# A change to a kernel

A Trainium2 kernel in Tile for eight cores. Each change is traced through the code before it is run; then its result is given, and at the end why.

## The reference

~~~python
import numpy as np
import jax
import jax.numpy as jnp
def _softmax(x, axis=-1):
    return jax.nn.softmax(x, axis=axis)
def _gelu(x):
    return jax.nn.gelu(x, approximate=True)
def _silu(x):
    return jax.nn.silu(x)
def _sigmoid(x):
    return jax.nn.sigmoid(x)
def _layernorm(x, axis=-1, eps=1e-05):
    m = jnp.mean(x, axis=axis, keepdims=True)
    v = jnp.var(x, axis=axis, keepdims=True)
    return (x - m) / jnp.sqrt(v + eps)
def _scatter_add(tgt, idx, src, axis=0):
    return tgt.at[idx].add(src)
def _segment_sum(src, seg, n):
    return jax.ops.segment_sum(src, seg, n)
kernel_name = 'mk_cond_resid_d2_seqx_r8_08b205'
def setup_float32(seed: int=0):
    np.random.seed(seed)
    _w = jnp.asarray
    def _rec_inputs():
        import jax
        import jax.numpy as jnp
        _rk = jax.random.key(0)
        x = -0.0003929 + 0.9999 * jax.random.normal(jax.random.fold_in(_rk, 1), (128, 32, 256), jnp.float32)
        _lenS = 32 - jax.random.randint(jax.random.fold_in(_rk, 7), (128,), 0, max(1, 32 // 4) + 1, jnp.int32)
        _lenS2 = 32 - jax.random.randint(jax.random.fold_in(_rk, 8), (128,), 0, max(1, 32 // 4) + 1, jnp.int32)
        cond_2048 = 0.00782532 + 1.00527 * jax.random.normal(jax.random.fold_in(_rk, 11), (128, 256), jnp.float32)
        return (x, cond_2048)
    x, cond_2048 = _rec_inputs()
    def _L0_cond_setup():
        import jax, jax.numpy as jnp
        import numpy as np
        HEADS = 16
        EPS = 1e-06
        def _rms_norm(x, g):
            xf = x.astype(jnp.float32)
            y = xf * jax.lax.rsqrt(jnp.mean(xf * xf, axis=-1, keepdims=True) + EPS)
            return y.astype(x.dtype) * g
        key = jax.random.key(0)
        ks = jax.random.split(key, 6)
        b, n, dim, emb_dim = (4, 256, 256, 256)
        d_head = dim // HEADS
        return {'x': jax.random.normal(ks[0], (b, n, dim), jnp.float32), 'emb': jax.random.normal(ks[1], (b, 1, emb_dim), jnp.float32), 'W_emb': jax.random.normal(ks[2], (emb_dim, 2 * dim), jnp.float32) * emb_dim ** (-0.5), 'b_emb': jnp.zeros((2 * dim,), jnp.float32), 'g_norm': jnp.ones((dim,), jnp.float32), 'W_qkv': jax.random.normal(ks[3], (dim, 3 * dim), jnp.float32) * dim ** (-0.5), 'g_q': jnp.ones((d_head,), jnp.float32), 'g_k': jnp.ones((d_head,), jnp.float32), 'W_out': jax.random.normal(ks[4], (dim, dim), jnp.float32) * dim ** (-0.5)}
    _L0_cond_all = _L0_cond_setup()
    _L0_cond_in = {k: v for k, v in _L0_cond_all.items() if k in ('W_emb', 'b_emb', 'g_norm', 'W_qkv', 'g_q', 'g_k', 'W_out')}
    del _L0_cond_all
    def _L1_cond_setup():
        import jax, jax.numpy as jnp
        import numpy as np
        B, T, D = (16, 128, 256)
        key = jax.random.key(0)
        k0, k1, k2, k3 = jax.random.split(key, 4)
        scale = 1.0 / np.sqrt(D)
        return {'initial_state': jax.random.normal(k0, (B, D), jnp.float32), 'inputs': jax.random.normal(k1, (B, T, D), jnp.float32), 'W_ih': jax.random.normal(k2, (D, 3 * D), jnp.float32) * scale, 'W_hh': jax.random.normal(k3, (D, 3 * D), jnp.float32) * scale, 'b_ih': jnp.zeros((3 * D,), jnp.float32), 'b_hh': jnp.zeros((3 * D,), jnp.float32)}
    _L1_cond_all = _L1_cond_setup()
    _L1_cond_in = {k: v for k, v in _L1_cond_all.items() if k in ('W_ih', 'W_hh', 'b_ih', 'b_hh')}
    del _L1_cond_all
    return {'x': x, 'cond_2048': cond_2048, 'L0_cond_W_emb': _L0_cond_in['W_emb'], 'L0_cond_b_emb': _L0_cond_in['b_emb'], 'L0_cond_g_norm': _L0_cond_in['g_norm'], 'L0_cond_W_qkv': _L0_cond_in['W_qkv'], 'L0_cond_g_q': _L0_cond_in['g_q'], 'L0_cond_g_k': _L0_cond_in['g_k'], 'L0_cond_W_out': _L0_cond_in['W_out'], 'L1_cond_W_ih': _L1_cond_in['W_ih'], 'L1_cond_W_hh': _L1_cond_in['W_hh'], 'L1_cond_b_ih': _L1_cond_in['b_ih'], 'L1_cond_b_hh': _L1_cond_in['b_hh']}
def reference_float32(x, cond_2048, L0_cond_W_emb, L0_cond_b_emb, L0_cond_g_norm, L0_cond_W_qkv, L0_cond_g_q, L0_cond_g_k, L0_cond_W_out, L1_cond_W_ih, L1_cond_W_hh, L1_cond_b_ih, L1_cond_b_hh):
    import jax
    import jax.numpy as jnp
    def _L0_cond_ref(x, emb, W_emb, b_emb, g_norm, W_qkv, g_q, g_k, W_out):
        import jax, jax.numpy as jnp
        import numpy as np
        HEADS = 16
        EPS = 1e-06
        def _rms_norm(x, g):
            xf = x.astype(jnp.float32)
            y = xf * jax.lax.rsqrt(jnp.mean(xf * xf, axis=-1, keepdims=True) + EPS)
            return y.astype(x.dtype) * g
        b, n, dim = x.shape
        h = HEADS
        d = dim // h
        scale_shift = emb @ W_emb + b_emb
        scale, shift = jnp.split(scale_shift, 2, axis=-1)
        xn = _rms_norm(x, g_norm) * (1.0 + scale) + shift
        qkv = xn @ W_qkv
        qkv = qkv.reshape(b, n, 3, h, d)
        q, k, v = jnp.moveaxis(qkv, 2, 0)
        q = jnp.swapaxes(q, 1, 2)
        k = jnp.swapaxes(k, 1, 2)
        v = jnp.swapaxes(v, 1, 2)
        q = _rms_norm(q, g_q)
        k = _rms_norm(k, g_k)
        logits = jnp.einsum('bhqd,bhkd->bhqk', q, k) * d ** (-0.5)
        attn = jax.nn.softmax(logits, axis=-1)
        o = jnp.einsum('bhqk,bhkd->bhqd', attn, v)
        o = jnp.swapaxes(o, 1, 2).reshape(b, n, dim)
        return o + o @ W_out
    def _L1_cond_ref(initial_state, inputs, W_ih, W_hh, b_ih, b_hh):
        import jax, jax.numpy as jnp
        import numpy as np
        B, T, D = (16, 128, 256)
        def cell(h, x):
            gi = x @ W_ih + b_ih
            gh = h @ W_hh + b_hh
            i_r, i_z, i_n = jnp.split(gi, 3, axis=-1)
            h_r, h_z, h_n = jnp.split(gh, 3, axis=-1)
            r = jax.nn.sigmoid(i_r + h_r)
            z = jax.nn.sigmoid(i_z + h_z)
            n = jnp.tanh(i_n + r * h_n)
            h_new = (1.0 - z) * n + z * h
            return (h_new, h_new)
        xs = jnp.swapaxes(inputs, 0, 1)
        _, hs = jax.lax.scan(cell, initial_state, xs)
        return jnp.swapaxes(hs, 0, 1)
    x = x + _L0_cond_ref(x, cond_2048[:, None, :], L0_cond_W_emb, L0_cond_b_emb, L0_cond_g_norm, L0_cond_W_qkv, L0_cond_g_q, L0_cond_g_k, L0_cond_W_out)
    x = x + _L1_cond_ref(cond_2048, x, L1_cond_W_ih, L1_cond_W_hh, L1_cond_b_ih, L1_cond_b_hh)
    return x
_drawn_inputs = setup_float32
def setup_float32(seed=0):
    import zlib
    import numpy as np
    out = dict(_drawn_inputs(seed))
    spreads = {'L0_cond_b_emb': (0.0, 0.1),
     'L0_cond_g_norm': (1.0, 0.2),
     'L0_cond_g_q': (1.0, 0.2),
     'L0_cond_g_k': (1.0, 0.2),
     'L1_cond_b_ih': (0.0, 0.318),
     'L1_cond_b_hh': (0.0, 0.46)}
    factors = {}
    for name, (base, spread) in spreads.items():
        noise = np.random.default_rng([zlib.crc32(name.encode()), seed]).standard_normal(out[name].shape)
        drawn = base * np.exp(spread * noise) if base else spread * noise
        out[name] = jnp.asarray(drawn.astype(out[name].dtype))
    for name, factor in factors.items():
        out[name] = (out[name] * factor).astype(out[name].dtype)
    return out
def setup_inputs():
    return {k: jnp.asarray(v).astype(jnp.bfloat16) for k, v in setup_float32(0).items()}
def reference(**inputs):
    out = reference_float32(**{k: v.astype(jnp.float32) for k, v in inputs.items()})
    return jax.tree.map(lambda v: v.astype(jnp.bfloat16), out)
~~~

## The kernel

This version passes the check below.

~~~python
import concourse.bass as bass
import concourse.tile as tile
from concourse import mybir
from concourse.masks import make_identity
BF = mybir.dt.bfloat16
F32 = mybir.dt.float32
AF = mybir.ActivationFunctionType
OP = mybir.AluOpType
ET = mybir.EngineType
AX = mybir.AxisListType
def input_shard_spec():
    sh = ("core_a", "core_b", "hbm")
    return {"x": (sh, None, None), "cond_2048": (sh, None)}
class Plan:
    HOP = {"P": 0.25, "A": 0.17, "D": 0.15, "L": 0.15, "X": 0.0}
    def __init__(self):
        self.ops, self.lastw, self.readers, self.pebank, self.bankrd, self.bonus = [], {}, {}, {}, {}, 0.0
    def at(self, name, t):
        self.op("X", 0.0, None, w=[name], start=t)
    def op(self, eng, dur, fn, r=(), w=(), b=(), start=0.0):
        i = len(self.ops)
        deps = set()
        for x in r:
            deps.add(self.lastw[x])
            self.readers.setdefault(x, set()).add(i)
        for x in w:
            deps |= self.readers.pop(x, set())
            if x in self.lastw:
                deps.add(self.lastw[x])
            self.lastw[x] = i
        for x in b:
            if x in self.pebank:
                deps.add(self.pebank[x])
            if eng == "P":
                deps |= self.bankrd.pop(x, set())
                self.pebank[x] = i
            else:
                self.bankrd.setdefault(x, set()).add(i)
        deps.discard(i)
        self.ops.append((eng, dur, fn, deps, tuple(b), start, self.bonus))
    def run(self, warm):
        n = len(self.ops)
        succ = [[] for _ in range(n)]
        for i, o in enumerate(self.ops):
            for d in o[3]:
                succ[d].append(i)
        tail = [0.0] * n
        for i in reversed(range(n)):
            o = self.ops[i]
            tail[i] = o[1] + max([tail[k] + (0.12 if self.ops[k][0] == o[0] and o[0] != "P" else 0.0 if self.ops[k][0] == o[0] else self.HOP[o[0]]) for k in succ[i]], default=0.0)
        tail = [tail[i] + self.ops[i][6] for i in range(n)]
        free, end = {}, [None] * n
        pe_end, rd_end = {}, {}
        left = [len(o[3]) for o in self.ops]
        ready = [i for i in range(n) if not left[i]]
        order = []
        while ready:
            best = None
            for i in ready:
                eng, dur, fn, deps, b, start, _ = self.ops[i]
                t = start
                for d in deps:
                    e2 = self.ops[d][0]
                    t = max(t, end[d] + (self.HOP[e2] if e2 != eng else 0.0 if eng == "P" else 0.12))
                for x in b:
                    t = max(t, (rd_end if eng == "P" else pe_end).get(x, 0.0) + 0.1)
                f = free.get(eng, 0.0) if eng != "X" else 0.0
                t0 = max(t, f)
                key = (t0, -tail[i])
                if best is None or t0 < best[0] - 1e-9 or (t0 <= best[0] + 1e-9 and -tail[i] < best[1]):
                    best = (t0, -tail[i], i)
            t0, _, i = best
            eng = self.ops[i][0]
            cand = i
            for k in ready:
                if self.ops[k][0] != eng or k == i:
                    continue
                o = self.ops[k]
                t = max(o[5], free.get(eng, 0.0))
                for d in o[3]:
                    e2 = self.ops[d][0]
                    t = max(t, end[d] + (self.HOP[e2] if e2 != eng else 0.0 if eng == "P" else 0.12))
                for x in o[4]:
                    t = max(t, (rd_end if eng == "P" else pe_end).get(x, 0.0) + 0.1)
                if t < t0 + 0.5 * self.ops[i][1] and tail[k] > tail[cand] and tail[k] - tail[i] > t - t0:
                    cand, tc_ = k, t
            if cand != i:
                i, t0 = cand, tc_
            eng, dur, fn, deps, b, start, _ = self.ops[i]
            if eng == "P" and t0 - free.get("P", t0) > 0.2:
                warm(free["P"], t0 - free["P"])
            end[i] = t0 + dur
            if eng != "X":
                free[eng] = end[i]
            for x in b:
                m = pe_end if eng == "P" else rd_end
                m[x] = max(m.get(x, 0.0), end[i] + (0.15 if eng == "P" else 0.0))
            if fn:
                fn()
            ready.remove(i)
            for k in succ[i]:
                left[k] -= 1
                if not left[k]:
                    ready.append(k)
def kernel(tc, ins, outs):
    nc = tc.nc
    out = outs[0]
    V_, A_, P_, T_ = nc.vector, nc.scalar, nc.gpsimd, nc.tensor
    def row(ap, n):
        return ap.rearrange("(o n) -> o n", o=1)
    def mm(o, l, r, start, stop=True):
        return T_.matmul(o, lhsT=l, rhs=r, start=start, stop=stop, skip_group_check=True)
    with tc.sbuf_pool(name="sb", bufs=1) as sb, tc.psum_pool(name="ps", bufs=1) as psp, \
            tc.manual_schedule(engines={ET.PE, ET.Activation, ET.DVE, ET.Pool}):
        PS = psp.tile([128, 8, 512], F32, name="PS")
        x_sb = sb.tile([128, 4, 256], BF, name="x_sb")
        cond = sb.tile([16, 256], BF, name="cond")
        wemb = sb.tile([128, 2, 512], BF, name="wemb")
        wqkv = sb.tile([128, 2, 768], BF, name="wqkv")
        wout = sb.tile([128, 2, 256], BF, name="wout")
        wih = sb.tile([128, 2, 768], BF, name="wih")
        whh = sb.tile([128, 2, 768], BF, name="whh")
        bemb = sb.tile([1, 512], BF, name="bemb")
        gn = sb.tile([1, 256], BF, name="gn")
        gqk = sb.tile([1, 2, 16], BF, name="gqk")
        ones = sb.tile([128, 512], BF, name="ones")
        V_.memset(ones[:], 1.0)
        bias2 = sb.tile([128, 768], BF, name="bias2")
        V_.memset(bias2[:], 0.0)
        xin = ins["x"][:, :, :].rearrange("(j g) t c -> (g t) j c", j=4)
        kp = lambda n: ins[n][:, :].rearrange("(k p) n -> p k n", p=128)
        nc.sync.dma_start(out=x_sb[:, 0:2], in_=xin[:, 0:2])
        nc.scalar.dma_start(out=x_sb[:, 2:4], in_=xin[:, 2:4])
        A_.preload_act_table_set("natural_log_exp_and_others")
        nc.sync.dma_start(out=cond[:], in_=ins["cond_2048"][:, :])
        nc.sync.dma_start(out=wemb[:], in_=kp("L0_cond_W_emb"))
        nc.sync.dma_start(out=wqkv[:], in_=kp("L0_cond_W_qkv"))
        ident = sb.tile([128, 128], BF, name="ident")
        make_identity(nc, ident[:])
        P_.dma_start(out=bemb[:], in_=row(ins["L0_cond_b_emb"][:], 512))
        P_.dma_start(out=gn[:], in_=row(ins["L0_cond_g_norm"][:], 256))
        mask8 = sb.tile([128, 8], BF, name="mask8")
        P_.memset(mask8[:], 1.0)
        P_.affine_select(out=mask8[:], in_=mask8[:], pattern=[[-16, 8]], compare_op=OP.is_ge, fill=0.0, base=0, channel_multiplier=1)
        P_.affine_select(out=mask8[:], in_=mask8[:], pattern=[[16, 8]], compare_op=OP.is_ge, fill=0.0, base=15, channel_multiplier=-1)
        P_.dma_start(out=gqk[:, 0], in_=row(ins["L0_cond_g_q"][:], 16))
        P_.dma_start(out=gqk[:, 1], in_=row(ins["L0_cond_g_k"][:], 16))
        P_.dma_start(out=bias2[0:1, :], in_=row(ins["L1_cond_b_ih"][:], 768))
        P_.dma_start(out=bias2[1:2, :], in_=row(ins["L1_cond_b_hh"][:], 768))
        wo = ins["L0_cond_W_out"][:, :].rearrange("(a k s d) n -> k s a d n", a=4, k=2, s=2)
        for k in range(2):
            for s in range(2):
                nc.sync.dma_start(out=wout[64 * s:64 * s + 64, k], in_=wo[k, s])
        nc.sync.dma_start(out=wih[:], in_=kp("L1_cond_W_ih"))
        nc.sync.dma_start(out=whh[:], in_=kp("L1_cond_W_hh"))
        eps = sb.tile([128, 1], F32, name="eps")
        V_.memset(eps[:], 1e-6)
        selc = sb.tile([2, 3], BF, name="selc")
        V_.memset(selc[:], 0.5)
        V_.memset(selc[:, 0:1], 1.0)
        V_.memset(selc[0:1, 1:2], 1.0)
        V_.memset(selc[0:1, 2:3], 0.0)
        seln = sb.tile([128, 128], BF, name="seln")
        V_.memset(seln[:], 0.0)
        V_.memset(seln[0:2], 0.5)
        V_.memset(seln[0:1], 1.0)
        bl = sb.tile([128, 2, 4, 32], BF, name="bl")
        V_.memset(bl[:], 0.0)
        trz = sb.tile([128, 32, 2], F32, name="trz")
        P_.memset(trz[:], 0.0)
        def warm(n, cols=128):
            for _ in range(n):
                mm(PS[:, 7, 512 - cols:512], ones[:, 0:128], ones[:, 0:cols], False)
        mm(PS[:, 7, :], ones[:, 0:128], ones[:], True)
        warm(4, 512)
        identh = sb.tile([128, 128], BF, name="identh")
        ident2 = sb.tile([128, 128], BF, name="ident2")
        ident4 = sb.tile([128, 128], BF, name="ident4")
        E32 = sb.tile([128, 2, 128], BF, name="E32")
        mc = sb.tile([128, 4], F32, name="mc")
        osum = sb.tile([128, 4, 16], BF, name="osum")
        perm = sb.tile([128, 2, 256], BF, name="perm")
        wa = sb.tile([128, 2, 768], BF, name="wa")
        G = sb.tile([128, 2, 16], BF, name="G")
        SH = sb.tile([128, 2, 128], BF, name="SH")
        condT = sb.tile([128, 2, 16], BF, name="condT")
        kcol = sb.tile([128, 1], F32, name="kcol")
        cols = sb.tile([128, 4], F32, name="cols")
        gqx = sb.tile([1, 2, 8, 16], BF, name="gqx")
        S = sb.tile([128, 2, 33, 16], BF, name="S")
        Bm = [sb.tile([128, 2, 16], BF, name=f"Bm{i}") for i in range(2)]
        Am = [sb.tile([128, 2, 16], BF, name=f"Am{i}") for i in range(2)]
        tz = [sb.tile([128, 32], F32, name=f"tz{i}") for i in range(2)]
        xr = sb.tile([128, 2, 2, 256], BF, name="xr")
        lns = sb.tile([128, 256], F32, name="lns")
        rsb = sb.tile([128, 256], F32, name="rsb")
        mask64 = sb.tile([128, 8, 8], BF, name="mask64")
        xf = sb.tile([128, 2, 2, 256], BF, name="xf")
        oneh = sb.tile([128, 16, 32], BF, name="oneh")
        SHW = sb.tile([128, 512], BF, name="SHW")
        vc = sb.tile([128, 16, 64], BF, name="vc")
        vbd = sb.tile([128, 64, 4, 16], BF, name="vbd")
        qbd = [sb.tile([128, 2, 16, 8, 8], BF, name=f"qbd{i}") for i in range(4)]
        kqs = [sb.tile([128, 2, 256], BF, name=f"kqs{i}") for i in range(4)]
        qn = [sb.tile([128, 2, 256], BF, name=f"qn{i}") for i in range(2)]
        sq = [sb.tile([128, 2, 256], BF, name=f"sq{i}") for i in range(4)]
        kh = [sb.tile([128, 512], BF, name=f"kh{i}") for i in range(2)]
        lnr = [sb.tile([128, 256], F32, name=f"lnr{i}") for i in range(4)]
        rT = [sb.tile([128, 256], BF, name=f"rT{i}") for i in range(4)]
        ssq = sb.tile([128, 4], F32, name="ssq")
        rr = sb.tile([128, 4], F32, name="rr")
        junk = [sb.tile([128, 256], BF, name=f"junk{i}") for i in range(4)]
        dg = [sb.tile([128, 128], BF, name=f"dg{i}") for i in range(4)]
        pes = [sb.tile([128, 16, 32], BF, name=f"pe{i}") for i in range(4)]
        pts = [sb.tile([128, 16, 32], BF, name=f"pt{i}") for i in range(4)]
        oTs = [sb.tile([128, 256], BF, name=f"oT{i}") for i in range(4)]
        sms = [sb.tile([128, 16], F32, name=f"sm{i}") for i in range(4)]
        nms = [sb.tile([128, 16], BF, name=f"nm{i}") for i in range(4)]
        x2T = sb.tile([128, 2, 32, 16], BF, name="x2T")
        bcol = sb.tile([128, 6, 3], F32, name="bcol")
        gir = [sb.tile([128, 8, 2, 16], BF, name=f"gir{i}") for i in range(2)]
        giz = [sb.tile([128, 8, 2, 16], BF, name=f"giz{i}") for i in range(2)]
        gin = [sb.tile([128, 8, 2, 16, 2], BF, name=f"gin{i}") for i in range(2)]
        every = sb.tile([128, 6, 8, 256], BF, name="every")
        stage = sb.tile([128, 6, 256], BF, name="stage")
        V_.memset(SH[:], 0.0)
        pl = Plan()
        phase = [0, 0]
        op = pl.op
        for name, t in (("x", 11.2), ("cond", 11.7), ("wemb", 12.7), ("wqkv", 13.9), ("wout", 14.6), ("wih", 16.1), ("gqk", 14.1), ("bias2", 14.9), ("whh", 17.3)):
            pl.at(name, t)
        pm = PS[:, 3]
        def consts():
            V_.tensor_scalar_mul(identh[:], ident[:], -0.5)
            V_.tensor_scalar_mul(ident2[:], ident[:], 2.0)
            V_.tensor_scalar_mul(ident4[:], ident[:], 4.0)
        def masks():
            V_.tensor_reduce(mc[:], mask8[:].rearrange("p (a s) -> p a s", s=2), op=OP.add, axis=AX.X)
            V_.tensor_copy(osum[:], mc[:].unsqueeze(2).to_broadcast([128, 4, 16]))
            V_.tensor_copy(mask64[:], mask8[:].unsqueeze(2).to_broadcast([128, 8, 8]))
        def bl_of():
            for i in range(2):
                V_.tensor_copy(bl[:, i, :, 8 * i:8 * i + 8], mask8[:].unsqueeze(1).to_broadcast([128, 4, 8]))
        pl.at("mask8", 11.2)
        pl.at("start", 11.0)
        pl.bonus = 3.0
        op("D", 0.16, bl_of, ["mask8"], ["bl"])
        op("D", 0.335, lambda: V_.tensor_copy(oneh[:], ident[:, 0:16].unsqueeze(2).to_broadcast([128, 16, 32])), ["mask8"], ["oneh"])
        op("D", 0.17, lambda: V_.tensor_copy(E32[:].rearrange("p i (h d) -> p (i h) d", d=16), ident[:, 0:16].unsqueeze(2).to_broadcast([128, 16, 16])), ["mask8"], ["E32"])
        op("D", 0.45, masks, ["mask8"], ["masks"])
        pl.bonus = 0.0
        pl.at("pool", 13.4)
        for i in range(4):
            op("DDLL"[i], 0.55 if i < 2 else 0.87, lambda i=i: (V_ if i < 2 else P_).memset(vbd[:, 16 * i:16 * i + 16].rearrange("p n a d -> p (n a d)"), 0.0), ["start" if i < 2 else "pool"], [f"vz{i}"])
        op("D", 0.3, lambda: V_.memset(perm[:], 0.0), ["start"], ["permz"])
        op("D", 0.4, consts, ["mask8"], ["consts"])
        for j in range(4):
            if j % 2 == 0:
                op("A", 0.4, lambda j=j: A_.activation(junk[j][:], x_sb[:, j], AF.Square, accum_out=ssq[:, j:j + 1]), ["x"], [f"ssq{j}"])
            else:
                op("D", 0.335, lambda j=j: V_.scalar_tensor_tensor(junk[j][:], x_sb[:, j], 1.0, x_sb[:, j], OP.mult, OP.mult, accum_out=ssq[:, j:j + 1]), ["x"], [f"ssq{j}"])
        op("A", 0.19, lambda: A_.activation(rr[:], ssq[:], AF.Ln, scale=1.0 / 256, bias=eps[:]), [f"ssq{j}" for j in range(4)], ["rr0"])
        op("A", 0.1, lambda: A_.activation(rr[:], rr[:], AF.Exp, scale=-0.5), ["rr0"], ["rr"])
        def cond_t():
            for k in range(2):
                mm(pm[:, k * 16:k * 16 + 16], cond[:, k * 128:k * 128 + 128], ident[0:16, 0:16], k == 0)
        op("P", 0.06, cond_t, ["cond"], ["pmc"], [3])
        op("D", 0.1, lambda: V_.tensor_copy(condT[:], pm[:, 0:32].rearrange("p (k b) -> p k b", k=2)), ["pmc"], ["condT"], [3])
        def emb():
            for m in range(2):
                mm(pm[:, 128 + m:129 + m], gn[:, m * 128:m * 128 + 128], ones[0:1, 0:1], False)
            for m in range(4):
                mm(pm[:, 64 + m * 16:80 + m * 16], bemb[:, m * 128:m * 128 + 128], ones[0:1, 0:16], False)
            for m in (2, 3, 0, 1):
                for k in range(2):
                    mm(pm[:, 64 + m * 16:80 + m * 16], wemb[:, k, m * 128:m * 128 + 128], condT[:, k], False)
        op("P", 0.4, emb, ["condT", "wemb"], ["pme"], [3])
        for j in range(4):
            pl.bonus = 36.0 - j
            op("D", 0.163, lambda j=j: V_.tensor_scalar_mul(dg[j][:], ident[:], rr[:, j:j + 1]), ["rr"], [f"dg{j}"])
            def xt(j=j):
                h, j2 = j // 2, j % 2
                for k in range(2):
                    mm(PS[:, 4 * h, k * 256 + j2 * 128:k * 256 + j2 * 128 + 128], x_sb[:, j, k * 128:k * 128 + 128], dg[j][:], j2 == 0 and k == 0)
            op("P", 0.12, xt, [f"dg{j}"], [f"xt{j}"], [4 * (j // 2)])
        pl.bonus = 30.0
        op("D", 0.1, lambda: V_.tensor_copy(SH[:, :, 0:16], pm[:, 96:128].rearrange("p (m b) -> p m b", m=2)), ["pme"], ["SH"], [3])
        op("D", 0.067, lambda: V_.tensor_copy(cols[:, 0:2], pm[:, 128:130]), ["pme"], ["cols0"], [3])
        op("D", 0.1, lambda: V_.scalar_tensor_tensor(G[:], pm[:, 64:96].rearrange("p (m b) -> p m b", m=2), 1.0, cols[:, 0:2].unsqueeze(2).to_broadcast([128, 2, 16]), OP.add, OP.mult), ["cols0"], ["G"], [3])
        def bc(a, h):
            return a[:, 8 * h:8 * h + 8].unsqueeze(2).to_broadcast([128, 8, 32])
        tok = lambda a: a.rearrange("p (b t) -> p b t", t=32)
        for c, bank in ((256, 6), (0, 5)):
            def shw(c=c, bank=bank):
                for k in range(2):
                    mm(PS[:, bank, 0:256], SH[:, k], wqkv[:, k, c:c + 256], k == 0)
            op("P", 0.25, shw, ["SH", "wqkv"], [f"pshw{c}"], [bank])
            op("A", 0.27, lambda c=c, bank=bank: A_.copy(SHW[:, c:c + 256], PS[:, bank, 0:256]), [f"pshw{c}"], [f"shw{c}"], [bank])
        for h in range(2):
            pl.bonus = 35.0 - h
            for k in range(2):
                dst = xr[:, k, h]
                op("D", 0.335, lambda h=h, k=k, dst=dst: V_.tensor_tensor(tok(dst), tok(PS[:, 4 * h, k * 256:k * 256 + 256]), bc(G[:, k], h), OP.mult),
                   [f"xt{2 * h}", f"xt{2 * h + 1}", "G"], [f"xm{h}{k}"], [4 * h])
        for h in (1, 0):
            for k in range(2):
                src = xr[:, k, h]
                op("L", 0.567, lambda h=h, k=k, src=src: P_.tensor_tensor(tok(xf[:, k, h]), tok(src), bc(SH[:, k, 0:16], h), OP.add), ["SH", f"xm{h}{k}"], [f"xf{h}{k}"])
        pl.bonus = 30.0
        def gcols():
            V_.tensor_copy(gqx[:], gqk[:].unsqueeze(2).to_broadcast([1, 2, 8, 16]))
        op("D", 0.135, gcols, ["gqk"], ["gqx"])
        def pcols():
            for s in range(2):
                mm(PS[:, 7, 256 + s:257 + s], gqx[:, s].rearrange("o h d -> o (h d)"), ones[0:1, 0:1], s == 0)
        op("P", 0.06, pcols, ["gqx"], ["pcols"], [7])
        def kc():
            V_.tensor_copy(cols[:, 2:4], PS[:, 7, 256:258])
            V_.scalar_tensor_tensor(kcol[:], cols[:, 2:3], 0.25, cols[:, 3:4], OP.mult, OP.mult)
        op("D", 0.26, kc, ["pcols"], ["kcol"], [7])
        GB = (1, 5, 2, 0)
        tile_of = lambda n, f: PS[:, GB[n], f * 256:f * 256 + 256]
        ssb = (PS[:, 3, 0:256], PS[:, 7, 0:256], PS[:, 3, 256:512], PS[:, 1, 0:256])
        flat = lambda a: a.rearrange("p a n -> p (a n)")
        def proj(n):
            for f in range(2):
                c0 = (256 if n < 2 else 0) + f * 128
                m = slice(c0, c0 + 128)
                for k in range(2):
                    st = f == 0 and k == 0
                    if n < 2:
                        mm(tile_of(n, f), wqkv[:, k, m], xr[:, k, n], st)
                    else:
                        mm(tile_of(n, f).rearrange("p (b t) -> p b t", t=16), wqkv[:, k, m], tok(flat((xr if n == 2 else xf)[:, k]))[:, :, 16 * (n - 2):16 * (n - 2) + 16], st)
        def proj_shift(n):
            for f in range(2):
                c0 = (256 if n < 2 else 0) + f * 128
                if n < 2:
                    mm(tile_of(n, f), SHW[:, c0:c0 + 128], flat(oneh[:, 8 * n:8 * n + 8]), False)
                else:
                    mm(tile_of(2, f).rearrange("p (b t) -> p b t", t=16), SHW[:, c0:c0 + 128], oneh[:, :, 0:16], False)
        def p_ss(n):
            for f in range(2):
                mm(ssb[n], flat(bl[:, f]), sq[n][:, f], f == 0)
        def p_rb(n):
            for f in range(2):
                mm(tile_of(n, f), E32[:, f], rT[n][:], f == 0)
        def p_mul(n):
            if n < 2:
                V_.scalar_tensor_tensor(kh[n][:], flat(kqs[n][:]), kcol[:], PS[:, GB[n]], OP.mult, OP.mult)
            else:
                V_.tensor_tensor(flat(qn[n - 2][:]), flat(kqs[n][:]), PS[:, GB[n]], OP.mult)
        def group(n):
            bk, sk = [GB[n]], [(3, 7, 3, 1)[n]]
            srcs = [["xm00", "xm01"], ["xm10", "xm11"], ["xm00", "xm01", "xm10", "xm11"], ["xf00", "xf01", "xf10", "xf11"]][n]
            op("P", 0.55, lambda: proj(n), srcs + ["wqkv"], [f"p{n}"], bk)
            if n < 3:
                op("P", 0.27, lambda: proj_shift(n), [f"p{n}", "oneh", "shw256" if n < 2 else "shw0"], [f"p{n}"], bk)
            op("A", 0.478, lambda: A_.copy(flat(kqs[n][:]), PS[:, GB[n]]), [f"p{n}"], [f"s{n}"], bk)
            if n < 3:
                op("D", 0.335, lambda: V_.tensor_tensor(sq[n][:], kqs[n][:], kqs[n][:], OP.mult), [f"s{n}"], [f"sq{n}"])
            else:
                op("A", 0.478, lambda: A_.activation(flat(sq[n][:]), PS[:, GB[n]], AF.Square), [f"p{n}"], [f"sq{n}"], bk)
            op("P", 0.25, lambda: p_ss(n), [f"sq{n}", "bl"], [f"ss{n}"], sk)
            op("A", 0.358, lambda: A_.activation(lnr[n][:], ssb[n], AF.Ln, scale=1.0 / 16, bias=eps[:]), [f"ss{n}"], [f"ln{n}"], sk)
            op("A", 0.307, lambda: A_.activation(rT[n][:], lnr[n][:], AF.Exp, scale=-0.5), [f"ln{n}"], [f"rT{n}"])
            op("P", 0.25, lambda: p_rb(n), [f"rT{n}", "E32"], [f"rb{n}"], bk)
            if n == 3:
                pl.bonus = 4.0
            op("D", 0.663, lambda: p_mul(n), [f"rb{n}", f"s{n}"] + (["kcol"] if n < 2 else []), [f"n{n}"], bk)
        def v_mm(h, b0):
            for b in range(b0, b0 + 2):
                for a in range(4):
                    for k in range(2):
                        mm(PS[32 * a:32 * a + 32, 4 * h, b * 64:b * 64 + 64], xf[:, k, h, b * 32:b * 32 + 32], wqkv[:, k, 512 + 64 * a:576 + 64 * a], b == 0 and k == 0)
        def v_ev(h):
            A_.copy(vc[:, 8 * h:8 * h + 8].rearrange("p b n -> p (b n)"), PS[:, 4 * h])
        def v_x(h, a):
            rows = slice(32 * a, 32 * a + 32)
            (P_ if a < 2 else V_).tensor_copy(vbd[rows, 32 * h:32 * h + 32, a], vc[rows, 8 * h:8 * h + 8].rearrange("p b (i d) -> p (b i) d", d=16))
        def values(h):
            for b in range(0, 8, 2):
                op("P", 0.3, lambda b=b: v_mm(h, b), [f"xf{h}0", f"xf{h}1", "wqkv"], [f"pv{h}"], [4 * h])
            op("A", 0.478, lambda: v_ev(h), [f"pv{h}"], [f"vc{h}"], [4 * h])
            for a in range(4):
                op("L" if a < 2 else "D", 0.55 if a < 2 else 0.25, lambda a=a: v_x(h, a), [f"vc{h}", f"vz{2 * h}", f"vz{2 * h + 1}"], [f"vbd{h}{a}"])
        def qbd_of(eng, c, f, u):
            src = qn[c // 2][:, f].rearrange("p (b t) -> p b t", t=16)[:, :, 8 * (c % 2):8 * (c % 2) + 8]
            eng.tensor_tensor(qbd[c][:, f, 8 * u:8 * u + 8], src[:, 8 * u:8 * u + 8].unsqueeze(2).to_broadcast([128, 8, 8, 8]),
                              mask64[:].unsqueeze(1).to_broadcast([128, 8, 8, 8]), OP.mult)
        def qbd_l(c, f, u):
            qbd_of(P_, c, f, u)
        Lb = lambda u: PS[:, 3 + u, 0:256]
        bs = lambda u: slice(8 * u, 8 * u + 8)
        bk_ = lambda a: a.rearrange("p (b k) -> p b k", k=32)
        def att_l(c, u, f):
            for b in range(8):
                mm(PS[64 * f:64 * f + 64, 3 + u, b * 32:b * 32 + 32], qbd[c][:, f, 8 * u + b].rearrange("p h t -> p (h t)"), kh[u][:, f * 256 + b * 32:f * 256 + b * 32 + 32], b == 0)
        def att_m(c, u):
            V_.tensor_reduce(nms[c][:, bs(u)], bk_(Lb(u)), op=OP.max, axis=AX.X, negate=True)
        def att_sub(c, u):
            mm(bk_(Lb(u)), ident[:], nms[c][:, bs(u)].unsqueeze(2).to_broadcast([128, 8, 32]), False)
        def att_exp(c, u):
            A_.activation(pes[c][:, bs(u)], bk_(Lb(u)), AF.Exp)
        def att_tr(c, u):
            V_.transpose(pts[c][:, bs(u)].rearrange("p b k -> p (b k)"), pes[c][:, bs(u)].rearrange("p b k -> p (b k)"))
        def att_av(c, d, n=4):
            for b in range(d, d + n):
                for k in range(2):
                    mm(PS[:, 5, k * 256 + b * 16:k * 256 + b * 16 + 16], vbd[:, 4 * b + 2 * k:4 * b + 2 * k + 2].rearrange("p i a d -> p (i a d)"),
                       pts[c][:, b, 16 * k:16 * k + 16], b == 0 and k == 0)
        def av_of(s):
            return PS[64 * s:64 * s + 64, 5].rearrange("p (n s t) -> p n s t", s=2, t=8)[:, :, s]
        def att_s(c):
            for i in range(4):
                s = i % 2
                mm(PS[64 * s:64 * s + 64, 4, 256 + (i // 2) * 128:384 + (i // 2) * 128].rearrange("p (b t) -> p b t", t=8), osum[:].rearrange("p a d -> p (a d)"),
                   pts[c][:, :, 8 * i:8 * i + 8], i < 2)
        def att_sev(c):
            A_.activation(lns[:], PS[:, 4, 256:512], AF.Ln)
            A_.activation(rsb[:], lns[:], AF.Exp, scale=-1.0)
        def att_div(c, s):
            rows = slice(64 * s, 64 * s + 64)
            V_.tensor_tensor(oTs[c][rows].rearrange("p (n t) -> p n t", t=8), av_of(s), rsb[rows].rearrange("p (n t) -> p n t", t=8), OP.mult)
        def att_sum(c, u):
            V_.tensor_reduce(sms[c][:, bs(u)], pes[c][:, bs(u)], op=OP.add, axis=AX.X)
            V_.reciprocal(sms[c][:, bs(u)], sms[c][:, bs(u)])
        def att_nrm(c, u):
            P_.tensor_tensor(pes[c][:, bs(u)], pes[c][:, bs(u)], sms[c][:, bs(u)].unsqueeze(2).to_broadcast([128, 8, 32]), OP.mult)
        def att_ev(c, s):
            (A_.copy if s == 0 else V_.tensor_copy)(oTs[c][64 * s:64 * s + 64].rearrange("p (n t) -> p n t", t=8), av_of(s))
        X = PS[:, 6, 0:256].rearrange("p (m n) -> p m n", m=2)
        def pro_x(c):
            for m in range(2):
                for j in range(4):
                    mm(X[:, m, j * 32:j * 32 + 32].rearrange("p (g t) -> p g t", g=4), x_sb[:, j, m * 128:m * 128 + 128], ident[:].rearrange("p (g t) -> p g t", g=4)[:, :, 8 * c:8 * c + 8], m == 0 and j == 0)
        def pro_o(c):
            for m in range(2):
                for k in range(2):
                    for w in (perm, wout):
                        mm(X[:, m], w[:, k, m * 128:m * 128 + 128], oTs[c][:, k * 128:k * 128 + 128], False)
        def x2_ev(c):
            A_.copy(x2T[:, :, 8 * c:8 * c + 8].rearrange("p m t b -> p m b t"), X.rearrange("p m (b t) -> p m b t", t=8))
        def logits(c, engs):
            for u in range(2):
                for f in range(2):
                    e = engs[2 * u + f]
                    op(e, 1.1 if e == "L" else 0.36, lambda e=e, f=f, u=u: qbd_of(P_ if e == "L" else V_, c, f, u), ["masks", f"n{2 + c // 2}"], [f"qbd{c}{f}{u}"])
            for u in range(2):
                for f in range(2):
                    op("P", 0.28, lambda f=f, u=u: att_l(c, u, f), [f"qbd{c}{f}{u}", f"n{u}"], [f"L{c}{u}{f}"], [3 + u])
        def scores(c):
            for u in range(2):
                op("D", 0.331, lambda u=u: att_m(c, u), [f"L{c}{u}0", f"L{c}{u}1"], [f"nm{c}{u}"], [3 + u])
            for u in range(2):
                op("P", 0.13, lambda u=u: att_sub(c, u), [f"nm{c}{u}"], [f"sb{c}{u}"], [3 + u])
                op("A", 0.264, lambda u=u: att_exp(c, u), [f"sb{c}{u}"], [f"e{c}{u}"], [3 + u])
        pl.bonus = 34.0
        group(0)
        group(2)
        pl.bonus = 32.0
        group(1)
        pl.bonus = 24.0
        for h in range(2):
            values(h)
        pl.bonus = 32.0
        logits(0, "DDDL")
        scores(0)
        pl.bonus = 26.0
        group(3)
        pl.bonus = 0.0
        def perms():
            for s in range(2):
                rows = slice(64 * s, 64 * s + 64)
                for k in range(2):
                    P_.tensor_copy(perm[rows, k].rearrange("p (a k s d) -> p k s a d", a=4, k=2, s=2)[:, k, s], ident[rows, 64 * s:64 * s + 64].rearrange("p (a d) -> p a d", d=16))
        op("L", 0.75, perms, ["n2", "permz"], ["perm"])
        pl.bonus = 20.0
        def pbias():
            for m in range(6):
                mm(PS[:, 7, 264 + 3 * m:267 + 3 * m], bias2[0:2, m * 128:m * 128 + 128], selc[:], m == 0)
        op("P", 0.18, pbias, ["bias2"], ["pbias"], [7])
        op("D", 0.083, lambda: V_.tensor_copy(bcol[:], PS[:, 7, 264:282].rearrange("p (m s) -> p m s", s=3)), ["pbias"], ["bcol"], [7])
        for i in range(2):
            for c in range(2):
                op("L", 0.24, lambda i=i, c=c: P_.tensor_copy(gin[i][:, :, c, :, 0], bcol[:, 4 + c, 2:3].unsqueeze(2).to_broadcast([128, 8, 16])), ["bcol"], [f"ginc{i}{c}"])
        pl.bonus = 30.0
        for u in range(2):
            op("D", 0.335, lambda u=u: att_tr(0, u), [f"e0{u}"], [f"pt0{u}"])
        op("P", 0.25, lambda: att_s(0), ["pt00", "pt01", "masks"], ["psm0"], [4])
        op("A", 0.68, lambda: att_sev(0), ["psm0"], ["sm0"], [4])
        op("A", 1.283, lambda: A_.preload_act_table_set("exp_and_others"), ["ln3", "rT3", "rT0", "rT1", "rT2", "sm0"], ["table"])
        for u in range(2):
            for d in (2 * u, 2 * u + 1):
                op("P", 0.23, lambda d=d: att_av(0, 4 * d), [f"pt0{u}"] + [f"vbd{u}{a}" for a in range(4)], [f"av0{d}"], [5])
        for s in range(2):
            op("D", 0.335, lambda s=s: att_div(0, s), ["sm0"] + [f"av0{d}" for d in range(4)], [f"oT0{s}"], [5])
        op("P", 0.25, lambda: pro_x(0), ["x"], ["X0"], [6])
        op("P", 0.4, lambda: pro_o(0), ["oT00", "oT01", "wout", "X0", "perm"], ["X0"], [6])
        op("A", 0.264, lambda: x2_ev(0), ["X0"], ["x20"], [6])
        pl.bonus = 20.0
        logits(1, "DDDL")
        scores(1)
        pl.bonus = 0.0
        for u in range(2):
            for f in range(2):
                op("L", 1.1, lambda f=f, u=u: qbd_l(2, f, u), ["n3", "masks"], [f"qbd2{f}{u}"])
        pl.bonus = 1.0
        op("D", 0.469, lambda: V_.tensor_scalar_mul(wa[:], whh[:], 0.5), ["whh", "pt00"], ["wa"])
        op("D", 0.077, lambda: V_.tensor_scalar_mul(S[:, :, 0], condT[:], -2.0), ["condT", "pt00"], ["S0"])
        op("D", 0.077, lambda: V_.tensor_scalar_mul(Bm[0][:], condT[:], 2.0), ["condT", "pt00"], ["B0"])
        R = PS[:, 0, 0:32]
        Z = PS[:, 1, 0:32]
        N = PS[:, 2, 0:64]
        so = PS[:, 2, 64:128]
        nn = PS[:, 2, 128:160]
        gsl = lambda gate: PS[:, (7, 7, 6)[gate], (0, 256, 256)[gate]:(256, 512, 512)[gate]].rearrange("p (c t b) -> p c t b", c=2, t=8)
        def gi_mm(g, gate):
            for c in range(2):
                m = slice(gate * 256 + c * 128, gate * 256 + c * 128 + 128)
                for k in range(2):
                    mm(gsl(gate)[:, c], wih[:, k, m], x2T[:, k, g * 8:(g + 1) * 8], c == 0 and k == 0)
                if gate == 2:
                    mm(gsl(gate)[:, c], bias2[:, m], seln[:].rearrange("o (t b) -> o t b", t=8), False)
        def gi_ev(g, gate):
            o = (gir, giz, gin)[gate][g % 2]
            o = (o[:, :, :, :, 1] if gate == 2 else o[:]).rearrange("p t c b -> p c t b")
            s = 1 if gate == 2 else 0
            if gate == 2:
                A_.copy(o, gsl(gate))
            else:
                V_.tensor_tensor(o, gsl(gate), bcol[:, gate * 2:gate * 2 + 2, s:s + 1].unsqueeze(3).to_broadcast([128, 2, 8, 16]), OP.add)
        def inject(t, gate):
            p, tl = (t // 8) % 2, t % 8
            mm((R, Z, N)[gate], (ident2, ident2, ident4)[gate][:], (gir, giz, gin)[gate][p][:, tl], True)
        def hmm(t, gate, W, v):
            for c in range(2):
                m = slice(gate * 256 + c * 128, gate * 256 + c * 128 + 128)
                for k in range(2):
                    if gate < 2:
                        mm((R, Z)[gate][:, c * 16:c * 16 + 16], W[:, k, m], v[:, k, :], False)
                    else:
                        mm(N[:, c * 32:c * 32 + 32].rearrange("p (b s) -> p b s", s=2), W[:, k, m],
                           v[:, k, :].unsqueeze(2).to_broadcast([128, 16, 2]), False)
        CH = [(0, 8), (8, 8), (16, 8), (24, 4), (28, 2), (30, 2)]
        v3 = lambda a: a.rearrange("p (c b) -> p c b", c=2)
        with tc.collective(replica_groups=[list(range(8))], shared_outs=[every[:]], sems=6) as cc:
            def out_x(c):
                t0, n = CH[c]
                for m in range(2):
                    mm(PS[0:16 * n, 5, m * 128:m * 128 + 128], x2T[:, m, t0:t0 + n].rearrange("p t b -> p (t b)"), ident[:], m == 0)
            def out_pe(c):
                t0, n = CH[c]
                for m in range(2):
                    mm(PS[0:16 * n, 5, m * 128:m * 128 + 128], S[:, m, t0 + 1:t0 + n + 1, :].rearrange("p t b -> p (t b)"), identh[:], False)
            def out_ev(c):
                n = CH[c][1]
                A_.copy(stage[0:16 * n, c], PS[0:16 * n, 5, 0:256])
            def out_bc(c):
                n = CH[c][1]
                cc.remote_dma_broadcast_einops(every[0:16 * n, c], stage[0:16 * n, c], remote_sem=cc.sems[c], repeat="R p f -> S p R f")
                cc.wait_inc(cc.sems[c], 16, acquire=[every[0:16 * n, c]])
            def out_dma(c, qs):
                t0, n = CH[c]
                for t in range(n):
                    qs[t % len(qs)].dma_start(out=out[:, t0 + t, :].rearrange("(r b) e -> b r e", r=8), in_=every[t * 16:t * 16 + 16, c])
            pl.bonus = 40.0
            gate_in = ["bcol", "ginc00", "ginc01", "ginc10", "ginc11"]
            for gate in (0, 1, 2):
                def first(gate=gate):
                    phase[0] = 1
                    gi_mm(0, gate)
                op("P", 0.25, first, ["x20", "wih", "bias2"], [f"pgi{gate}"], [(7, 7, 6)[gate]])
            for gate in (0, 1, 2):
                op("A" if gate == 2 else "D", 0.264 if gate == 2 else 0.335, lambda gate=gate: gi_ev(0, gate), [f"pgi{gate}"] + gate_in, [f"gi{gate}"], [(7, 7, 6)[gate]])
            def warm_plan(t, gap):
                if 15.5 < t < 18.8:
                    return
                b = 7 if phase[0] == 0 else 3
                for _ in range(int((gap - 0.1) / 0.08 if t > 18.8 else (gap - 0.15) / (0.11 if t < 13.0 else 0.08))):
                    mm(PS[:, b, 384:512], ones[:, 0:128], ones[:, 0:128], False)
            pl.run(warm_plan)
            for _ in range(6):
                mm(PS[:, 3, 384:512], ones[:, 0:128], ones[:, 0:128], False)
            fill, real = {}, {}
            def put(t, n, *fs):
                fill.setdefault(t, []).extend(fs)
                real[t] = real.get(t, 0) + n
            for c in (2, 3):
                for u in range(2):
                    put(8 * c - 15 + u, 256, lambda c=c, u=u: att_l(c, u, 0), lambda c=c, u=u: att_l(c, u, 1))
            for f in range(2):
                for u in range(2):
                    put(2 + u, 0, lambda f=f, u=u: qbd_l(3, f, u))
            for c in (3, 2, 1):
                e = 8 * c
                if c > 1:
                    put(e - 12, 0, lambda c=c: att_m(c, 0))
                    put(e - 11, 256, lambda c=c: att_sub(c, 0), lambda c=c: att_m(c, 1), lambda c=c: att_exp(c, 0))
                    put(e - 10, 256, lambda c=c: att_sub(c, 1), lambda c=c: att_exp(c, 1))
                put(e - 8, 256, lambda c=c: pro_x(c), lambda c=c: att_sum(c, 0), lambda c=c: att_nrm(c, 0))
                put(e - 7, 0, lambda c=c: att_sum(c, 1), lambda c=c: att_nrm(c, 1))
                put(e - 6, 0, lambda c=c: att_tr(c, 0))
                put(e - 5, 256, lambda c=c: att_av(c, 0, 8), lambda c=c: att_tr(c, 1))
                put(e - 4, 256, lambda c=c: att_av(c, 8, 8), lambda c=c: att_ev(c, 0), lambda c=c: att_ev(c, 1))
                put(e - 3, 1024, lambda c=c: pro_o(c), lambda c=c: x2_ev(c))
                put(e - 2, 1024, lambda c=c: gi_mm(c, 0), lambda c=c: gi_mm(c, 1), lambda c=c: gi_ev(c, 0))
                put(e - 1, 512, lambda c=c: gi_mm(c, 2), lambda c=c: gi_ev(c, 2))
            for c, b in enumerate((8, 16, 25)):
                put(b, 512, lambda c=c: out_x(c), lambda c=c: out_pe(c), lambda c=c: out_ev(c))
                put(b + 1, 0, lambda c=c: out_bc(c), lambda c=c: out_dma(c, [nc.sync]))
            put(28, 256, lambda: out_x(3), lambda: out_pe(3), lambda: out_ev(3))
            put(29, 0, lambda: out_bc(3), lambda: out_dma(3, [nc.sync]))
            put(30, 256, lambda: out_x(4), lambda: out_pe(4), lambda: out_ev(4))
            put(31, 256, lambda: out_bc(4), lambda: out_dma(4, [nc.sync]), lambda: out_x(5))
            for t in range(32):
                n = (768 - real.get(t, 0) + 128) // 256
                bank = 7 if t % 8 in (0, 1, 2, 3, 4) and t < 24 else 3 if t > 23 or t % 8 == 7 else 5
                for _ in range(max(n, 0)):
                    put(t, 0, lambda bank=bank: mm(PS[:, bank, 256:512], ones[:, 0:128], ones[:, 0:256], False))
            for t in range(32):
                q = t % 2
                inject(t, 0)
                if t > 0:
                    hmm(t, 0, wa, Am[q])
                inject(t, 1)
                if t > 0:
                    hmm(t, 1, wa, Am[q])
                hmm(t, 0, whh, Bm[q])
                inject(t, 2)
                if t > 0:
                    hmm(t, 2, wa, Am[q])
                hmm(t, 2, whh, Bm[q])
                hmm(t, 1, whh, Bm[q])
                A_.activation(trz[:, :, 1], R, AF.Tanh, scale=0.25)
                A_.activation(tz[q][:], Z, AF.Tanh, scale=-0.25)
                V_.tensor_tensor_scan(so, trz[:].rearrange("p a s -> p (a s)"), N, 0.0, OP.mult, OP.add)
                An = Am[1 - q][:]
                Bn = Bm[1 - q][:]
                V_.scalar_tensor_tensor(An, v3(tz[q][:]), 1.0, S[:, :, t], OP.subtract, OP.mult)
                A_.activation(nn, so.rearrange("p (a s) -> p a s", s=2)[:, :, 1], AF.Tanh, scale=0.25)
                V_.scalar_tensor_tensor(Bn, v3(tz[q][:]), 1.0, v3(nn), OP.add, OP.mult)
                for f in fill.get(t, []):
                    f()
                V_.scalar_tensor_tensor(S[:, :, t + 1], An, -0.5, Bn, OP.mult, OP.subtract)
                if t in (6, 14, 22):
                    gi_ev(t // 8 + 1, 1)
            out_pe(5)
            out_ev(5)
            out_bc(5)
            out_dma(5, [nc.sync])
~~~

## The check

Each version is built for the chip and then run in the instruction-level simulator with its race detector on. The run must end, and the outputs must be finite and agree with the reference within bounds. A version can fail by a data race, a semaphore race, a deadlock, NaN or inf, wrong values, a read of memory that it has not written, or a refusal by the build. The simulator fills memory that was never written with NaN and refuses most reads of bytes that still belong to an earlier tile. Tile gives a tile its slot at its first write; tiles of one tag take their slots in the order in which the code first writes them, while other ready work may be reordered; a deadlock over slots is found when the kernel is built.

## Change 1, to the kernel above

~~~diff
--- before.py
+++ after.py
@@ -606,7 +606,7 @@
                 put(e - 3, 1024, lambda c=c: pro_o(c), lambda c=c: x2_ev(c))
                 put(e - 2, 1024, lambda c=c: gi_mm(c, 0), lambda c=c: gi_mm(c, 1), lambda c=c: gi_ev(c, 0))
                 put(e - 1, 512, lambda c=c: gi_mm(c, 2), lambda c=c: gi_ev(c, 2))
-            for c, b in enumerate((8, 16, 25)):
+            for c, b in enumerate((11, 18, 25)):
                 put(b, 512, lambda c=c: out_x(c), lambda c=c: out_pe(c), lambda c=c: out_ev(c))
                 put(b + 1, 0, lambda c=c: out_bc(c), lambda c=c: out_dma(c, [nc.sync]))
             put(28, 256, lambda: out_x(3), lambda: out_pe(3), lambda: out_ev(3))
~~~

### Trace

1. Single hunk: the loop `for c, b in enumerate((8, 16, 25))` becomes `(11, 18, 25)`. The triple `out_x(c)`, `out_pe(c)`, `out_ev(c)` moves from trip 8 to 11 for c=0 and from 16 to 18 for c=1. `out_bc` and `out_dma` move to 12 and 19. Touched: PSUM bank 5 columns 0:256, `stage`, `every`, `cc.sems[0]`, `cc.sems[1]`, and the counts in `real` that set the filler matmuls.

2. Are the data for the moved output ready? `out_pe(0)` reads `S[:, m, 1:9, :]`. S index 8 is written by `V_.scalar_tensor_tensor(S[:, :, t + 1], ...)` at t=7, before trip 11. `out_pe(1)` reads S 9..16, whose last write is at t=15, before trip 18. The x2T steps 0..7 and 8..15 come from the plan and from `x2_ev(1)` at trip 5. All are written before being read.

3. Filler counts use `n = (768 - real + 128) // 256`. Trip 8 now has real = 256 (`pro_x(2)`, at e-8 with e=16), so n=2 on bank 7 columns 256:512. Trip 11 has 256+512=768, so n=0. Trip 16 has 256, so n=2 on bank 7. Trip 18 has 512, so n=1 on bank 7. Does this harm the gate data in bank 7? `gi_ev(t // 8 + 1, 1)` at t=6 and t=14 has been emitted before trips 8 and 16, and the next `gi_mm` is at 14 and 22 and opens with start. The new filler columns are dead.

4. Semaphores: each chunk uses its own `cc.sems[c]` with one `wait_inc(..., 16)`. The order 0,1,2 of chunks stays 12, 19, 26. `stage` and `every` are indexed by c, so no chunk reuses another's bytes.

5. Who else uses bank 5 near trip 11? The loop `for c in (3, 2, 1)` fills for c=2, e=16: trip 11 gets `att_av(c, 0, 8)` and `att_tr(c, 1)`; trip 12 gets `att_av(c, 8, 8)`, `att_ev(c, 0)` and `att_ev(c, 1)`. These `put` calls precede the output loop, so in trip 11 the order is att_av(2,0,8), att_tr(2,1), out_x(0), out_pe(0), out_ev(0).

6. Does out_x(0) overlap live values? `att_av` writes `PS[:, 5, k * 256 + b * 16 : ... + 16]`. In trip 11, b=0..7 fills columns 0:128 (k=0) and 256:384 (k=1). These are not read until `att_ev(2, s)` in trip 12. `out_x(0)` has n=8, so it writes `PS[0:128, 5, m*128:m*128+128]`, all partitions and columns 0:256, with start on m == 0. Columns 0:128 are therefore overwritten with transposed x2, and out_pe adds -0.5 S.

7. What about the accumulate bits? The start on out_x m=0 clears them over the whole 2 KiB bank, as the Trainium skill's PSUM page states, then out_x sets columns 0:256. In trip 12, `att_av(2, 8, 8)` passes start only for b == 0, hence never. Its k=0 columns 128:256 have the bit set, so it adds onto chunk 0's output values. Its k=1 columns 384:512 have the bit clear and overwrite, which is right. Columns 256:384 keep their data.

8. Consequence: `att_ev(2, s)` copies `av_of(s)`, whose n runs over both k halves of the bank, into `oTs[2]`. The k=0 half, 128 of 256 columns, carries x2 and S data in place of or on top of attention values. `pro_o(2)` at trip 13 multiplies that by `perm` and `wout`, `x2_ev(2)` writes x2T steps 16..23, and the recurrence and the outputs from step 16 on use it. The stray values have the scale of the activations, order one, and are finite.

9. Is it a race instead? Both writers are on PE, and the skill's PSUM page says matmuls' PSUM writes land in issue order. The ACT read by out_ev(0) and the later att_av write overlap in columns 128:256 of one tile, so Tile orders them. The corruption is ordered.

10. Trip 18, c=1: att_av(3) starts at e-5 = 19, with e=24, and opens with start at b=0. Trip 18 holds `att_tr(3, 0)` and no bank 5 user other than the output. That move is clean, and chunk 0's own output is also read intact by out_ev(0) before trip 12.

11. Weighing: semaphores, fillers and readiness close. The one finding is certain on every schedule: out_x(0) destroys half of the attention sums of chunk 2 between their write and read. The forecast is finite, wrong output from time step 16 onwards.

Verdict before the run: it gives wrong values (chance of passing: 3 in 100).

### Result

The version gave wrong values.

~~~text
AssertionError: relative error 5.605252e-01 > 2e-2
assert 0.560525228788228 < 0.02
~~~

## Trying a fix

Steps 6 to 8 found it: the relative error 5.605252e-01 against 2e-2 fits chunk 2's damaged half of bank 5 spreading from time step 16. `out_x(0)` must run outside trips 11 and 12; trip 10 suffices and remains later than 8.

~~~diff
--- before.py
+++ after.py
@@ -607,5 +607,5 @@
                 put(e - 2, 1024, lambda c=c: gi_mm(c, 0), lambda c=c: gi_mm(c, 1), lambda c=c: gi_ev(c, 0))
                 put(e - 1, 512, lambda c=c: gi_mm(c, 2), lambda c=c: gi_ev(c, 2))
-            for c, b in enumerate((11, 18, 25)):
+            for c, b in enumerate((10, 18, 25)):
                 put(b, 512, lambda c=c: out_x(c), lambda c=c: out_pe(c), lambda c=c: out_ev(c))
                 put(b + 1, 0, lambda c=c: out_bc(c), lambda c=c: out_dma(c, [nc.sync]))
~~~

In trip 10 bank 5 holds nothing live, and `out_ev(0)` is emitted before `att_av(2, 0, 8)` opens the bank with start in trip 11. Trip 10 then counts 256 from `att_l(3, 1, ...)` plus 512, so no filler. The trip 8 fillers land in bank 7 after `gi_ev(1, 1)` and before the next `gi_mm`. Chunk 1 at trip 18 ends before trip 19. A second fault hidden by the first is unlikely. Chance of passing: 96 in 100.

The patched version passed the check.

The run confirms that with `out_x(0)` in trip 10 the sums of chunk 2 survive and trip 18 is clean for chunk 1; it was not run on a chip. The patch cures the fault and gives up one trip of chunk 0's delay. The cause's "must run outside trips 11 and 12" is too strong: put in trip 12, `out_x(0)` would follow both `att_ev(2, s)` calls, so trip 12 is another place.

## Why change 1 failed

The deciding rule is buffer lifetime, from the code: bank 5 serves both the attention sums and the output transposes, and an accumulation split over two trips owns its columns until its read. The Trainium skill's PSUM page supplies the rest: a matmul without start adds where the bit is set. Before the change, trip 8 lay between `att_ev` at trip 4 and `att_av` at 11, and trip 16 between 12 and 19. A chip would be harmed too, since the overwrite is in program order (not run on a chip).

The trace in hindsight. The forecast was right, by the right cause. Steps 5 to 8 decided it, and they hold. Step 11 overstates one thing: between their write and read only columns 0:128 are destroyed, a quarter of chunk 2's sums; columns 128:256, the other wrong quarter, are spoiled when trip 12 adds onto them, as step 7 says. Step 9's doubt, a race instead of ordered corruption, is settled for the simulator: it ran to the comparison and reported values only. Step 10's clean verdict on trip 18 is borne out by the patched version, which keeps that move and passes.

To carry over. When a change moves work between trips of a hand-scheduled loop, list the users of its PSUM bank before and after the new place, in earlier trips as well as later ones. Check that the moved work overwrites no value still waiting for its read, and that it neither clears nor sets written-bits on which matmuls still to come without start depend.
